# A change to a kernel

A Trainium2 kernel in raw Bass. Each change is traced through the code before it is run; then its result is given, and at the end why.

## The inputs

From the reference program:

~~~python
kernel_name = 'mk_gnn_preln_d4_gnn_r32_513a4c'
~~~

The reference program's inputs, by name, type and shape:

~~~text
x: float32 [3125, 128]
src: int32 [53125]
dst: int32 [53125]
edge_attr_128: float32 [53125, 128]
L0_gnn_Wq_w: float32 [128, 128]
L0_gnn_Wq_b: float32 [128]
L0_gnn_Wk_w: float32 [128, 128]
L0_gnn_Wk_b: float32 [128]
L0_gnn_Wv_w: float32 [128, 128]
L0_gnn_Wv_b: float32 [128]
L0_gnn_We_w: float32 [128, 128]
L0_gnn_We_b: float32 [128]
L0_gnn_a_w: float32 [1, 128]
L0_gnn_a_b: float32 [1]
L1_gnn_W: float32 [3, 128, 128]
L1_gnn_a_src: float32 [3, 128]
L1_gnn_a_dst: float32 [3, 128]
L1_gnn_b: float32 [3, 128]
L2_gnn_high_atts: float32 [1, 128]
L2_gnn_diff_atts: float32 [1, 128]
L3_gnn_W1: float32 [3, 128, 128]
L3_gnn_b1: float32 [3, 128]
L3_gnn_gamma: float32 [3, 128]
L3_gnn_beta: float32 [3, 128]
L3_gnn_bn_mean: float32 [3, 128]
L3_gnn_bn_var: float32 [3, 128]
L3_gnn_W2: float32 [3, 128, 128]
L3_gnn_b2: float32 [3, 128]
~~~

## The kernel

This version passes the check below. Parts that the changes do not touch are left out, as marked.

~~~python
import numpy as np
import concourse.bass as bass
from concourse import mybir
from contextlib import ExitStack
fp32 = mybir.dt.float32
bf16 = mybir.dt.bfloat16
fp16 = mybir.dt.float16
i32 = mybir.dt.int32
ALU = mybir.AluOpType
ACT = mybir.ActivationFunctionType
AX = mybir.AxisListType
N = 3125
E = 53125
D = 128
P = 128
NB = -(-N // P)
NP = NB * P
# ... lines 18 to 22 left out
EP = 125
ET = E // EP
GT = 5
EG = ET // GT
CT_TILES = 6
SUPER = P * CT_TILES
NSUP = -(-E // SUPER)
TAIL = E - (NSUP - 1) * SUPER
WIN = 56
GWIN = 50
SLOTS = 3
# ... lines 34 to 39 left out
def build(nc, T, out, stop=99):
    ctx = ExitStack()
    with ctx:
        stage_sems = []
        def sem(name):
            stage_sems.append(nc.alloc_semaphore(name=name))
            return stage_sems[-1]
# ... lines 47 to 50 left out
        def sb(scope, name, shape, dt):
            return scope.enter_context(nc.sbuf_tensor(name, shape, dt))
# ... lines 53 to 60 left out
        counts = sb(ctx, "counts", [P, NB, NP], bf16)
        ident = sb(ctx, "ident", [P, P], fp32)
        identb = sb(ctx, "identb", [P, P], bf16)
# ... lines 64 to 87 left out
        def tables():
            with ExitStack() as s:
                xN = sb(s, "t_x", [P, NB, D], fp32)
                hN = sb(s, "t_h", [P, NB, D], fp32)
# ... lines 92 to 106 left out
                with nc.Block() as block:
# ... lines 108 to 143 left out
                    def _(dve):
# ... lines 145 to 151 left out
                        for g in range(NG):
# ... lines 153 to 155 left out
                            nc.vector.tensor_tensor(
                                qkv[:, :, :, :].rearrange("p t b d -> p b t d"),
                                pQ[:, :, 0:3 * D].rearrange("p b (t d) -> p b t d", t=3),
                                brow[:, 0:3, :].unsqueeze(1).broadcast_to([P, GB, 3, D]), ALU.add).then_inc(q_sb, 1)
# ... lines 160 to 166 left out
                    def _(pe):
                        pe.wait_ge(id_made, 1)
                        pe.wait_ge(w_in, 16 * 7)
                        for k in range(3):
                            nc.tensor.transpose(pQ[:, 0, k * D:(k + 1) * D], wraw[:, k, :], ident[:, :]).then_inc(w_tr, 1)
                        pe.wait_ge(w_sb, 1)
                        pe.wait_ge(h_ready, 1)
                        for g in range(NG):
                            if g:
                                pe.wait_ge(tr_sb, g)
                            for k in range(GB):
                                nc.tensor.transpose(pT[:, k * P:(k + 1) * P], hN[:, g * GB + k, :], ident[:, :]).then_inc(tr, 1)
# ... lines 179 to 184 left out
        def edges():
            HB = [(0, 9), (9, 18), (18, NB)]
            QT = CT_TILES // 2
            QW = QT * P
            NT = NSUP * CT_TILES
            IN_INC = 16 * 4
            with ExitStack() as s:
                iota = sb(s, "e_iota", [P, NB * WIN], fp16)
                key = sb(s, "e_key", [P, NSUP, CT_TILES], fp32)
# ... lines 194 to 206 stand in the diff
                k_win = sb(s, "e_kwin", [P, 2, 3, D], bf16)
                weT = sb(s, "e_weT", [P, D], fp32)
                a_row = sb(s, "e_a", [P, D], fp32)
                a_bias = sb(s, "e_ab", [P, 1], fp32)
                idx = sb(s, "e_idx", [P, 4, QT], i32)
                idk = sb(s, "e_idk", [P, 4, QT], i32)
                dots = sb(s, "e_dots", [P, CT_TILES], fp32)
# ... lines 214 to 219 stand in the diff
                pC = pb(s, "e_pC", [P, 1536])
                pT = [pb(s, f"e_pT{q}", [P, 512]) for q in range(2)]
# ... lines 222 to 228 stand in the diff
                q_ready = [sem(f"e_q_ready{p}") for p in range(4)]
                k_ready = [sem(f"e_k_ready{p}") for p in range(4)]
                step = Chain("e_dve", nc.vector)
                full = NSUP - 1
                rows = TAIL // CT_TILES
                left = TAIL - rows * CT_TILES
                e_rows = T["edge_attr_128"]
                e_view = e_rows[0:full * SUPER, :].rearrange("(s p j) d -> p s j d", p=P, j=CT_TILES)
                s_view = s_dram[0:NSUP * SUPER].rearrange("(s p j) -> p s j", p=P, j=CT_TILES)
                with nc.Block() as block:
                    @block.sync
                    def _(sp):
                        sp.wait_ge(S["pad"], 2)
                        for name, to in (("src", src_i), ("dst", dst_i)):
                            v = T[name]
                            m = full * SUPER
                            sp.dma_start(to[:, 0:full, :], v[0:m].rearrange("(s p j) -> p s j", p=P, j=CT_TILES)).then_inc(S["idx_in"], 16)
                            sp.dma_start(to[0:rows, full, :], v[m:m + rows * CT_TILES].rearrange("(p j) -> p j", j=CT_TILES)).then_inc(S["idx_in"], 16)
                            sp.dma_start(to[rows:rows + 1, full, 0:left], v[m + rows * CT_TILES:E].unsqueeze(0)).then_inc(S["idx_in"], 16)
# ... lines 248 to 250 left out
                        sp.dma_start(a_row[:, :], T["L0_gnn_a_w"].broadcast_to([P, D])).then_inc(S["w_in"], 16)
                        sp.dma_start(a_bias[:, :], T["L0_gnn_a_b"].unsqueeze(0).broadcast_to([P, 1])).then_inc(S["w_in"], 16)
                        def load_window(i, par):
                            at = sp.value_load(win_i[0:1, bass.ds(i, 1)], min_val=0, max_val=NP - WIN)
                            sp.dma_start(k_win[0:WIN, par, :, :], k_parts[bass.ds(at, WIN), :, :]).then_inc(in_ready[par], 16)
                        def load(i, par):
                            sp.wait_ge(S["mm_done"], i * 2 + 2)
                            for p0, p1 in ((0, P // 2), (P // 2, P)):
                                sp.dma_start(e_in[p0:p1, par, :, :], e_view[p0:p1, bass.ds(i, 1), :, :].squeeze(1)).then_inc(in_ready[par], 16)
# ... lines 260 to 287 left out
                    def _(pool):
# ... lines 289 to 293 left out
                        pool.wait_ge(S["prep"], 2)
                        def gather(h, par, q, general):
                            i, g, slot = h * 2 + par, h * 4 + (par * 2 + q), par * 2 + q
                            pool.wait_ge(S["z_copied"], g + 3)
                            if general:
                                nc.gpsimd.tensor_copy(idk[:, slot, :], dst_i[:, bass.ds(i, 1), q * QT:(q + 1) * QT].squeeze(1))
                            nc.gpsimd.tensor_copy(idx[:, slot, :], src_i[:, bass.ds(i, 1), q * QT:(q + 1) * QT].squeeze(1)).then_inc(S["idx_ready"], 1)
                            pool.wait_ge(S["idx_ready"], g + 1)
                            pool.sem_inc(S["gate"], 1)
                            for k in range(QT):
                                nc.gpsimd.indirect_dma_start(out=z[:, slot, k, :], out_offset=None, in_=q_table,
                                                             in_offset=bass.IndirectOffsetOnAxis(ap=idx[:, slot, k:k + 1], axis=0),
                                                             compute_op=ALU.add).then_inc(q_ready[slot], 16)
                            if general:
                                pool.wait_ge(q_ready[slot], h * (16 * QT) + 16 * QT)
                                pool.sem_inc(S["gate"], 1)
                                for k in range(QT):
                                    nc.gpsimd.indirect_dma_start(out=z[:, slot, k, :], out_offset=None, in_=k_table,
                                                                 in_offset=bass.IndirectOffsetOnAxis(ap=idk[:, slot, k:k + 1], axis=0),
                                                                 compute_op=ALU.add).then_inc(k_ready[slot], 16)
# ... lines 314 to 322 left out
                            gathers(False)
                    @block.scalar
                    def _(act):
                        act.wait_ge(S["we_tr"], 1)
# ... lines 327 to 338 stand in the diff
                    @block.vector
                    def _(dve):
                        nc.vector.memset(src_i[:, full, :], 0).then_inc(S["pad"], 1)
# ... lines 342 to 358 stand in the diff
                        step(nc.vector.tensor_scalar(tmp, tmp, 0.0, None, ALU.is_ge))
                        step(nc.vector.tensor_tensor(good, good, tmp, ALU.mult))
                        step(nc.vector.tensor_scalar(dstf, dstf, float(N), None, ALU.is_lt))
                        step(nc.vector.tensor_tensor(good, good, dstf, ALU.mult))
                        step(nc.vector.tensor_tensor(key[:, :, :], key[:, :, :], good, ALU.mult))
                        step(nc.vector.tensor_scalar(key[:, :, :], key[:, :, :], 1.0, None, ALU.subtract))
                        step(nc.vector.tensor_tensor(dstf, dstf, good, ALU.subtract))
                        nc.vector.tensor_reduce(small[:, 0:1], dstf.rearrange("p s j -> p (s j)"), AX.X, ALU.max).then_inc(S["fl_r"], 1)
# ... lines 367 to 370 left out
                        nc.vector.scalar_tensor_tensor(win_p[:, :], flag[:, 0:1].broadcast_to([P, NSUP]), -2.0 * NP, win_p[:, :],
                                                       ALU.mult, ALU.add).then_inc(S["prep"], 1)
                        dve.wait_ge(S["prep"], 2)
                        dve.sem_inc(S["dot_done"], 4)
                        dve.sem_inc(S["stored"], 1)
                        dve.sem_inc(S["score"], 1)
                        def edge_loop(general):
                            def make_dst_oh(h, par):
                                i = h * 2 + par
                                dve.wait_ge(in_ready[par], h * IN_INC + IN_INC)
                                dve.wait_ge(S["mm_done"], i * 2 + 2)
                                nc.vector.tensor_scalar(dst_oh[0:WIN, par, :], dst_row[0:WIN, par, :], win_p[0:WIN, bass.ds(i, 1)], None,
                                                        ALU.is_equal).then_inc(S["doh_ready"], 1)
                            def make_oh(i, n):
                                dve.wait_ge(S["oh_used"], i * CT_TILES + n + 1)
                                nc.vector.tensor_scalar(lo_oh[:, n % SLOTS, :], iota[:, 0:P], lo[:, bass.ds(i, 1), n:n + 1].squeeze(1), None, ALU.is_equal)
                                nc.vector.tensor_scalar(key_oh[:, n % SLOTS, :], iota[:, :], key[:, bass.ds(i, 1), n:n + 1].squeeze(1), None,
# ... lines 388 to 399 stand in the diff
                                dve.wait_ge(ready[slot], h * (16 * QT) + 16 * QT)
                                v = z[:, slot, :, :].rearrange("p t d -> p (t d)")
                                nc.vector.scalar_tensor_tensor(v, v, SLOPE, v, ALU.mult, ALU.max).then_inc(S["own"], 1)
                                dve.wait_ge(S["own"], g + 1)
                                if q == 0:
                                    dve.wait_ge(S["score"], i + 1)
                                for k in range(QT):
                                    n = q * QT + k
                                    ins = nc.vector.tensor_tensor_reduce(out=z[:, slot, k, :], in0=z[:, slot, k, :], in1=a_row[:, :], scale=1.0,
                                                                         scalar=0.0, op0=ALU.mult, op1=ALU.add, accum_out=dots[:, n:n + 1])
                                ins.then_inc(S["dot_done"], 1)
# ... lines 411 to 438 stand in the diff
                        general = dve.value_load(flag[0:1, 0:1], min_val=0, max_val=1)
                        with dve.If(general > 0):
                            edge_loop(True)
# ... lines 442 to 444 left out
                        nc.vector.tensor_scalar(scores[0:EP, :], scores[0:EP, :], a_bias[0:EP, 0:1], None, ALU.add)
                    @block.tensor
                    def _(pe):
                        pe.sem_inc(S["mm_done"], 4)
                        pe.sem_inc(S["oh_used"], SLOTS)
                        pe.wait_ge(S["w_in"], 48)
                        nc.tensor.transpose(pT[0][:, 0:D], weT[:, :], ident[:, :]).then_inc(S["we_tr"], 1)
# ... lines 452 to 454 left out
                        nc.tensor.transpose(pS[0:1, 0:P], small[:, 0:1], ident[:, :]).then_inc(S["fl_t"], 1)
                        pe.wait_ge(S["fl_r"], 2)
                        nc.tensor.matmul(pS[:, P:P + 1], ones_row[0:1, :], small[0:1, 1:2], start=True, stop=True).then_inc(S["fl_b"], 1)
                        def group(h, par, q):
                            i, g = h * 2 + par, h * 4 + (par * 2 + q)
                            if q == 0:
                                pe.wait_ge(in_ready[par], h * IN_INC + IN_INC)
                            pe.wait_ge(S["eT_ready"], g + 1)
                            for k in range(QT):
# ... lines 464 to 470 stand in the diff
                                    ins = nc.tensor.matmul(pC[:, a * 512:a * 512 + (b1 - b0) * WIN], lo_oh[:, n % SLOTS, :],
                                                           key_oh[:, n % SLOTS, b0 * WIN:b1 * WIN], start=(n == 0), stop=(n == CT_TILES - 1), skip_group_check=True)
                                ins.then_inc(S["oh_used"], 1)
                            pe.wait_ge(S["eT_ready"], g + 3)
                            pe.wait_ge(S["doh_ready"], i + 1)
                            pe.wait_ge(S["z_copied"], g + 1)
                            for k in range(QT):
                                nc.tensor.matmul(pZ[q][:, k * P:(k + 1) * P], eT[:, q, k * P:(k + 1) * P], weT[:, :], start=(k == 0), stop=False,
                                                 skip_group_check=True)
# ... lines 480 to 484 left out
                            ins.then_inc(S["mm_done"], 1)
# ... lines 486 to 491 left out
        def general_counts(flag, iota, key, lo, src_i, dst_i, z, e_in, zeros, key_oh, lo_oh, small, pC, HB):
            NT = NSUP * CT_TILES
            hi, dstf, rel, good = (t[:, 2 * (k % 2):2 * (k % 2) + 2].rearrange("p a t d -> p (a t d)")[:, 0:NT] if t is z else
# ... lines 495 to 497 left out
            zero = zeros[:, 0, :]
            S = {n: sem(f"c_{n}") for n in ("made", "used", "zeroed", "stored", "own")}
# ... lines 500 to 502 left out
            with nc.Block() as block:
                @block.vector
                def _(dve):
                    with dve.If(dve.value_load(flag[0:1, 0:1], min_val=0, max_val=1) > 0):
# ... lines 507 to 516 left out
                        dve.sem_inc(S["own"], 1)
                        with dve.Fori(0, NP // GWIN) as w:
                            def own(n, ins):
# ... lines 520 to 528 left out
                            nc.vector.tensor_scalar(start, start, float(GWIN), None, ALU.add).then_inc(S["own"], 1)
# ... lines 530 to 539 left out
                            ins.then_inc(S["stored"], 1)
                @block.tensor
                def _(pe):
                    with pe.If(pe.value_load(flag[0:1, 0:1], min_val=0, max_val=1) > 0):
                        pe.wait_ge(S["zeroed"], 1)
                        pe.sem_inc(S["stored"], 1)
                        with pe.Fori(0, NP // GWIN) as w:
                            pe.wait_ge(S["stored"], w + 1)
                            for a, (b0, b1) in enumerate(HB):
                                nc.tensor.matmul(pC[:, a * 512:a * 512 + (b1 - b0) * GWIN], zero[:, 0:P], zero[:, 0:(b1 - b0) * GWIN], start=True, stop=False,
                                                 skip_group_check=True)
# ... lines 551 to 557 left out
        def edge_softmax(hN):
            HC = 25
            LS = 5
            with ExitStack() as s:
                dst_i = sb(s, "s_dst_i", [P, ET + 2], i32)
                dstF = sb(s, "s_dstF", [P, ET + 2], fp32)
                link = sb(s, "s_link", [P, ET + 1], fp32)
                pen = sb(s, "s_pen", [P, ET + 1], fp32)
                fwd = sb(s, "s_fwd", [P, ET], fp32)
                bwd = sb(s, "s_bwd", [P, ET], fp32)
                col = sb(s, "s_col", [P, 4], fp32)
# ... lines 569 to 591 stand in the diff
                    @block.sync
                    def _(sp):
                        sp.wait_ge(pad, 1)
                        sp.dma_start(dst_i[0:EP, 1:ET + 1], T["dst"].rearrange("(p j) -> p j", p=EP)).then_inc(idx_in, 16)
                        sp.dma_start(dst_i[1:EP, 0:1], T["dst"][ET - 1:E - ET:ET].unsqueeze(1), allow_slow_non_contiguous=True).then_inc(idx_in, 16)
                        sp.dma_start(dst_i[0:EP - 1, ET + 1:ET + 2], T["dst"][ET:E:ET].unsqueeze(1), allow_slow_non_contiguous=True).then_inc(idx_in, 16)
                    @block.gpsimd
                    def _(pool):
                        nc.gpsimd.iota(iota[:, :], pattern=[[1, P]], base=0, channel_multiplier=0,
# ... lines 601 to 606 stand in the diff
                        nc.vector.memset(dst_i[:, :], -1).then_inc(pad, 1)
                        dve.wait_ge(idx_in, 48)
                        v = slice(0, EP)
                        step(nc.vector.tensor_copy(dstF[v, :], dst_i[v, :]))
                        step(nc.vector.tensor_tensor(link[v, :], dstF[v, 0:ET + 1], dstF[v, 1:ET + 2], ALU.is_equal))
                        step(nc.vector.tensor_scalar(pen[v, :], link[v, :], BIG, BIG, ALU.mult, ALU.subtract))
                        step(nc.vector.tensor_reduce(col[v, 1:2], link[v, 0:ET], AX.X, ALU.min))
                        step(nc.vector.tensor_reduce(col[v, 2:3], link[v, 1:ET + 1], AX.X, ALU.min))
                        val = scores
                        for n, (back, kind) in enumerate(passes):
# ... lines 617 to 627 left out
                            nc.vector.tensor_scalar(col[v, 3:4], col[v, 3:4], BIG if kind == "max" else 1.0,
                                                    BIG if kind == "max" else 0.0, ALU.mult, ALU.subtract).then_inc(row_ready, 1)
# ... lines 630 to 637 left out
                            nc.vector.tensor_copy(rowc[0:1, 1, v], rowc[0:1, 0, 1:EP + 1] if back else rowc[0:1, 0, 0:EP]).then_inc(rc_ready, 1)
# ... lines 639 to 641 left out
                            if n == 1:
                                step(nc.vector.tensor_tensor(fwd[v, :], fwd[v, :], bwd[v, :], ALU.max))
                                nc.vector.tensor_tensor(scores[v, :], scores[v, :], fwd[v, :], ALU.subtract).then_inc(c_ready, 1)
# ... lines 645 to 649 left out
                        for k in range(3):
                            step(nc.vector.tensor_copy(alpha[v, k, :], fwd[v, :]))
                            if k < 2:
                                step(nc.vector.tensor_tensor(fwd[v, :], fwd[v, :], alpha[v, k, :], ALU.subtract))
                        step(nc.vector.tensor_scalar(dst_i[v, :], dst_i[v, :], P - 1, None, ALU.bitwise_and))
                        step(nc.vector.tensor_copy(lo[v, :], dst_i[v, 1:ET + 1]))
# ... lines 656 to 675 stand in the diff
                    def _(act):
                        act.wait_ge(c_ready, 1)
                        nc.scalar.activation(scores[0:EP, :], scores[0:EP, :], ACT.Exp).then_inc(c_ready, 1)
                    @block.tensor
                    def _(pe):
                        v = slice(0, EP)
                        for n in range(4):
                            pe.wait_ge(row_ready, n + 1)
                            nc.tensor.transpose(pR[0:1, 0:EP], col[v, 0:1], ident[v, v]).then_inc(row_t, 1)
                            nc.tensor.transpose(pR[0:1, P:P + EP], col[v, 3:4], ident[v, v]).then_inc(row_t, 1)
# ... lines 686 to 700 stand in the diff
                st = sb(s, f"{tag}_st", [P, 4, NB], fp32)
# ... lines 702 to 707 stand in the diff
                        if first:
                            sp.wait_ge(pad, 1)
                            load_x(sp, xN, x_in)
                            sp.dma_start(vN[:, :, :], node_view(v_table)).then_inc(x_in, 16)
                        else:
                            sp.dma_start(xN[:, :, :], node_view(x_dram)).then_inc(x_in, 16)
                        sp.wait_ge(x_new, 1)
                        if last:
                            sp.dma_start(out[0:FULL * P, :].rearrange("(b p) d -> p b d", p=P), xN[:, 0:FULL, :]).then_inc(x_out, 16)
                            sp.dma_start(out[FULL * P:N, :], xN[0:REST, FULL, :]).then_inc(x_out, 16)
                            sp.wait_ge(x_out, 32)
                        else:
                            sp.dma_start(node_view(x_dram), xN[:, :, :]).then_inc(x_out, 16)
                            sp.wait_ge(x_out, 16)
                    @block.scalar
                    def _(act):
                        if not last:
                            act.wait_ge(var_ready, 1)
# ... lines 726 to 731 stand in the diff
                            step(nc.vector.tensor_tensor(vN[:, :, :], vN[:, :, :], alpha_sum[:, :].unsqueeze(2).broadcast_to([P, NB, D]), ALU.mult))
                            add = vN
                        else:
                            dve.wait_ge(x_in, 16)
                            add = hN
                        nc.vector.tensor_tensor(xN[:, :, :], xN[:, :, :], add[:, :, :], ALU.add).then_inc(x_new, 1)
                        dve.wait_ge(x_new, 1)
                        if not last:
                            layernorm_relu(step, dve, xN, hN, vN, st, tag, var_ready, std_ready)
                            nc.vector.tensor_scalar(hN[:, :, :], hN[:, :, :], 0.0, None, ALU.max)
# ... lines 742 to 762 left out
        def gat(layer, hN):
            tag = f"g{layer}"
            wide = D + 2
            with ExitStack() as s:
# ... lines 767 to 869 left out
                with nc.Block() as block:
                    @block.scalar
                    def _(act):
                        def exponentials(c, par):
                            for b in range(NB):
                                if b == 0:
                                    act.wait_ge(S["r_ready"], c + 1)
                                last = b - SLOTS + NB if b >= SLOTS else max(x for x in range(NB) if x % SLOTS == b % SLOTS)
# ... lines 878 to 940 left out
                    def _(pe):
# ... lines 942 to 948 left out
                        def products(c, b):
                            pe.wait_ge(S["p_ready"], c * NB + b + 1)
                            for k in range(GB):
                                ins = nc.tensor.matmul(pO[:, bank_of(k, D + 1):bank_of(k, D + 1) + D + 1], e1[:, b % SLOTS, k * P:(k + 1) * P],
                                                       val[:, b, :], start=(b == 0 and k in (0, 3)), stop=(b == NB - 1), skip_group_check=True)
                            ins.then_inc(S["p_used"], 1)
# ... lines 955 to 968 left out
            S = {n: sem(f"{tag}x_{n}") for n in ("own", "ready", "turned", "reduced")}
# ... lines 970 to 998 left out
        def local_attention(hN):
            tag = "l2"
            WD = D + 1
            with ExitStack() as s:
# ... lines 1003 to 1005 left out
                parts = space[:, :].bitcast(bf16)[:, 0:3 * NB * WD].rearrange("p (b t w) -> p b t w", b=NB, t=3)
# ... lines 1007 to 1020 left out
                pC = pb(s, f"{tag}_pC", [P, 1024])
# ... lines 1022 to 1053 left out
        def one_shift(hN, tag, val, parts, turn, fin, al, A, rng, flag, pTurn, pO):
            WD = D + 1
# ... lines 1056 to 1058 left out
            with nc.Block() as block:
# ... lines 1060 to 1077 left out
                def _(dve):
                    with dve.If(dve.value_load(flag[0:1, 0:1], min_val=0, max_val=1) < 1):
# ... lines 1080 to 1092 left out
                        def finish(b, par):
                            def own(n, ins):
# ... lines 1095 to 1110 left out
                def _(pe):
                    with pe.If(pe.value_load(flag[0:1, 0:1], min_val=0, max_val=1) < 1):
                        pe.sem_inc(S["used"], 2)
                        def turned(b, g):
# ... lines 1115 to 1140 left out
        def own_shifts(hN, tag, val, acc, e2, ones, al, ap, amax, rng, flag, pA, pB, pC, pO):
# ... lines 1142 to 1147 left out
            with nc.Block() as block:
                @block.scalar
                def _(act):
                    with act.If(act.value_load(flag[0:1, 0:1], min_val=0, max_val=1) > 0):
                        act.sem_inc(S["e_ready"], 1)
                        act.sem_inc(S["tanh"], 1)
                        with act.Fori(0, NG) as c:
                            for b in range(NB):
                                if b == 0:
                                    act.wait_ge(S["r_ready"], c + 1)
                                last = b - SLOTS + NB if b >= SLOTS else max(x for x in range(NB) if x % SLOTS == b % SLOTS)
# ... lines 1159 to 1207 left out
                def _(pe):
                    with pe.If(pe.value_load(flag[0:1, 0:1], min_val=0, max_val=1) > 0):
                        def turned(b, c, bank):
# ... lines 1211 to 1245 left out
        def gin(hN):
# ... lines 1247 to 1250 left out
            with ExitStack() as s:
                hT = sb(s, "i_hT", [P, NP], fp32)
                parts = sb(s, "i_parts", [P, NB, 3, D], bf16)
# ... lines 1254 to 1263 left out
                flat = hN[:, :, :].rearrange("p b d -> p (b d)")
                with nc.Block() as block:
# ... lines 1266 to 1328 left out
                    def _(dve):
# ... lines 1330 to 1332 left out
                        nc.vector.tensor_scalar(cols[:, VAR], cols[:, VAR], EPS, None, ALU.add).then_inc(S["sd"], 1)
# ... lines 1334 to 1338 left out
                        nc.vector.tensor_tensor(cols[:, BETA], cols[:, BETA], cols[:, B1], ALU.add).then_inc(S["bn"], 1)
# ... lines 1340 to 1342 left out
                        for l in range(L):
# ... lines 1344 to 1351 left out
                            with dve.Fori(0, NP // W // 2) as i:
                                for k in range(2):
                                    v = hT[:, bass.ds(i * (2 * W) + k * W, W)]
                                    dve.wait_ge(S["agg"], i * 2 + (base + k + 1))
                                    nc.vector.tensor_tensor(v, pZ[k][:, 0:W], v, ALU.add).then_inc(S["z_ready"], 1)
                            for g in range(NG):
                                dve.wait_ge(S["tr"], (l + 1) * NG + g + 1)
                                nc.vector.tensor_copy(flat[:, g * CHUNK:(g + 1) * CHUNK], pT[:, 0:CHUNK]).then_inc(S["tr_used"], 1)
                            dve.wait_ge(S["tr_used"], (l + 2) * NG)
        tables()
        end_stage()
        if stop >= 2:
            edges()
# ... lines 1365 to 1373 stand in the diff
            end_stage()
_INS = ['x', 'src', 'dst', 'edge_attr_128', 'L0_gnn_Wq_w', 'L0_gnn_Wq_b', 'L0_gnn_Wk_w', 'L0_gnn_Wk_b', 'L0_gnn_Wv_w',
        'L0_gnn_Wv_b', 'L0_gnn_We_w', 'L0_gnn_We_b', 'L0_gnn_a_w', 'L0_gnn_a_b', 'L1_gnn_W', 'L1_gnn_a_src',
        'L1_gnn_a_dst', 'L1_gnn_b', 'L2_gnn_high_atts', 'L2_gnn_diff_atts', 'L3_gnn_W1', 'L3_gnn_b1', 'L3_gnn_gamma',
# ... lines 1378 to 1391 left out
~~~

## The check

Each version is built for the chip and then run in the instruction-level simulator with its race detector on. The run must end, and the outputs must be finite and agree with the reference within bounds. A version can fail by a data race, a semaphore race, a deadlock, NaN or inf, wrong values, a read of memory that it has not written, or a refusal by the build. The simulator fills memory that was never written with NaN and refuses most reads of bytes that still belong to an earlier tile.

## Change 1, to the kernel above

~~~diff
--- before.py
+++ after.py
@@ -194,13 +194,13 @@
                 lo = sb(s, "e_lo", [P, NSUP, CT_TILES], fp32)
                 src_i = sb(s, "e_srci", [P, NSUP, CT_TILES], i32)
                 win_i = sb(s, "e_wi", [P, NSUP], i32)
-                win_f = sb(s, "e_wf", [P, NSUP], fp32)
                 win_p = sb(s, "e_wp", [P, NSUP], fp32)
                 part = sb(s, "e_part", [P, 1], fp32)
                 key_oh = sb(s, "e_koh", [P, SLOTS, NB * WIN], bf16)
                 lo_oh = sb(s, "e_loh", [P, SLOTS, P], bf16)
                 e_in = sb(s, "e_e", [P, 2, CT_TILES, D], fp32)
                 eT = sb(s, "e_eT", [P, 2, QW], fp32)
+                win_f = eT[:, 1, QW - NSUP:QW]
                 z = sb(s, "e_z", [P, 4, QT, D], fp32)
                 dst_row = sb(s, "e_drow", [P, 2, SUPER], i32)
                 dst_oh = sb(s, "e_doh", [P, 2, SUPER], bf16)
@@ -214,6 +214,7 @@
                 small = sb(s, "e_small", [P, 4], fp32)
                 ones_row = sb(s, "e_ones", [1, P], fp32)
                 flag = sb(s, "e_flag", [P, 1], i32)
+                found = sb(s, "e_found", [P, NB * WIN], bf16)
                 dst_i = sb(s, "e_dsti", [P, NSUP, CT_TILES], i32)
                 dstf = z[:, 0:2, :, :].rearrange("p a t d -> p (a t d)")[:, 0:NT].rearrange("p (s j) -> p s j", s=NSUP)
                 tmp = z[:, 2:4, :, :].rearrange("p a t d -> p (a t d)")[:, 0:NT].rearrange("p (s j) -> p s j", s=NSUP)
@@ -222,7 +223,7 @@
                 pZ = [pb(s, f"e_pZ{q}", [P, 512]) for q in range(2)]
                 pS = pb(s, "e_pS", [P, 512])
                 names = ("pad", "idx_in", "w_in", "const", "we_tr", "we_sb", "prep", "fl_t", "fl_r", "fl_b", "gate", "tr_done", "eT_ready",
-                         "oh_ready", "oh_used", "doh_ready", "stored", "mm_done", "z_copied", "dot_done", "idx_ready", "own", "score", "out",
+                         "oh_ready", "oh_used", "doh_ready", "found", "stored", "mm_done", "z_copied", "dot_done", "idx_ready", "own", "score", "out",
                          "back")
                 S = {n: sem(f"e_{n}") for n in names}
                 in_ready = [sem(f"e_in_ready{p}") for p in range(2)]
@@ -327,12 +328,20 @@
                         nc.scalar.activation(weT[:, :], pT[0][:, 0:D], ACT.Copy).then_inc(S["we_sb"], 1)
                         act.sem_inc(S["eT_ready"], 2)
                         act.sem_inc(S["z_copied"], 2)
+                        act.sem_inc(S["found"], 1)
                         with act.Fori(0, NSUP // 2) as h:
                             for n in range(4):
                                 g, q = h * 4 + n, n % 2
                                 act.wait_ge(S["tr_done"], g + 1)
                                 act.wait_ge(S["mm_done"], g + 3)
                                 nc.scalar.activation(eT[:, q, :], pT[q][:, 0:QW], ACT.Copy).then_inc(S["eT_ready"], 1)
+                                if q == 1:
+                                    i = h * 2 + n // 2
+                                    act.wait_ge(S["oh_used"], i * CT_TILES + CT_TILES + SLOTS)
+                                    act.wait_ge(S["stored"], i + 1)
+                                    for a, (b0, b1) in enumerate(HB):
+                                        ins = nc.scalar.activation(found[:, b0 * WIN:b1 * WIN], pC[:, a * 512:a * 512 + (b1 - b0) * WIN], ACT.Copy)
+                                    ins.then_inc(S["found"], 1)
                                 act.wait_ge(S["mm_done"], g + 5)
                                 act.wait_ge(S["dot_done"], g + 1)
                                 nc.scalar.activation(z[:, n, :, :].rearrange("p t d -> p (t d)"), pZ[q][:, 0:QW], ACT.Copy).then_inc(S["z_copied"], 1)
@@ -342,17 +351,17 @@
                         nc.vector.memset(dst_i[:, full, :], NP - 1).then_inc(S["pad"], 1)
                         dve.wait_ge(S["idx_in"], 16 * 7)
                         dve.wait_ge(S["const"], 2)
-                        step(nc.vector.tensor_copy(win_f[:, :], win_i[:, :]))
-                        step(nc.vector.tensor_scalar(win_f[:, :], win_f[:, :], float(NP - WIN), None, ALU.min))
-                        nc.vector.tensor_copy(win_i[:, :], win_f[:, :]).then_inc(S["prep"], 1)
-                        step(nc.vector.tensor_scalar(win_p[:, :], win_f[:, :], part[:, 0:1], None, ALU.add))
+                        step(nc.vector.tensor_copy(win_f, win_i[:, :]))
+                        step(nc.vector.tensor_scalar(win_f, win_f, float(NP - WIN), None, ALU.min))
+                        nc.vector.tensor_copy(win_i[:, :], win_f).then_inc(S["prep"], 1)
+                        step(nc.vector.tensor_scalar(win_p[:, :], win_f, part[:, 0:1], None, ALU.add))
                         step(nc.vector.tensor_copy(dstf, dst_i[:, :, :]))
                         step(nc.vector.tensor_scalar(tmp.bitcast(i32), src_i[:, :, :], P - 1, None, ALU.bitwise_and))
                         step(nc.vector.tensor_copy(lo[:, :, :], tmp.bitcast(i32)))
                         step(nc.vector.tensor_copy(key[:, :, :], src_i[:, :, :]))
                         step(nc.vector.tensor_tensor(key[:, :, :], key[:, :, :], lo[:, :, :], ALU.subtract))
                         step(nc.vector.tensor_scalar(key[:, :, :], key[:, :, :], WIN / P, 1.0, ALU.mult, ALU.add))
-                        step(nc.vector.tensor_tensor(tmp, dstf, win_f[:, :].unsqueeze(2).broadcast_to([P, NSUP, CT_TILES]), ALU.subtract))
+                        step(nc.vector.tensor_tensor(tmp, dstf, win_f.unsqueeze(2).broadcast_to([P, NSUP, CT_TILES]), ALU.subtract))
                         step(nc.vector.tensor_tensor(key[:, :, :], key[:, :, :], tmp, ALU.add))
                         good = eT[:, :, :].rearrange("p a n -> p (a n)")[:, 0:NT].rearrange("p (s j) -> p s j", s=NSUP)
                         step(nc.vector.tensor_scalar(good, tmp, float(WIN), None, ALU.is_lt))
@@ -388,12 +397,10 @@
                                                         ALU.is_equal).then_inc(S["oh_ready"], 1)
                             def store(i):
                                 at = dve.value_load(win_i[0:1, bass.ds(i, 1)], min_val=0, max_val=NP - WIN)
-                                dve.wait_ge(S["oh_used"], i * CT_TILES + CT_TILES + SLOTS)
+                                dve.wait_ge(S["found"], i + 2)
                                 dve.wait_ge(S["stored"], i + 1)
-                                for a, (b0, b1) in enumerate(HB):
-                                    v = counts[:, b0:b1, bass.ds(at, WIN)]
-                                    ins = nc.vector.tensor_tensor(v, v, pC[:, a * 512:a * 512 + (b1 - b0) * WIN].rearrange("p (b w) -> p b w", w=WIN), ALU.add)
-                                ins.then_inc(S["stored"], 1)
+                                v = counts[:, :, bass.ds(at, WIN)]
+                                nc.vector.tensor_tensor(v, v, found[:, :].rearrange("p (b w) -> p b w", w=WIN), ALU.add).then_inc(S["stored"], 1)
                             def dot(h, par, q):
                                 i, g, slot = h * 2 + par, h * 4 + (par * 2 + q), par * 2 + q
                                 ready = k_ready if general else q_ready
@@ -411,28 +418,27 @@
                             def copy_scores(i):
                                 dve.wait_ge(S["dot_done"], i * 2 + 6)
                                 nc.vector.tensor_copy(scores[:, bass.ds(i * CT_TILES, CT_TILES)], dots[:, :]).then_inc(S["score"], 1)
-                            def supertile(h, par, first=False):
+                            def supertile(h, par, early=False):
                                 i = h * 2 + par
                                 before = (h, 0) if par else (h - 1, 1)
+                                make_dst_oh(h, par)
                                 for n in range(CT_TILES):
                                     make_oh(i, n)
-                                    if n == 0:
-                                        make_dst_oh(h, par)
-                                    if first:
-                                        continue
-                                    if n == 1:
+                                    if n == 2 and not (early and par == 0):
                                         store(i - 1)
-                                    if n == 3:
+                                    if n == 3 and not early:
+                                        dot(h - 1, par, 1)
+                                        copy_scores(i - 2)
+                                    if n == 5 and not (early and par == 0):
                                         dot(*before, 0)
-                                    if n == 5:
-                                        dot(*before, 1)
-                                        copy_scores(i - 1)
-                            supertile(0, 0, first=True)
-                            supertile(0, 1)
+                            supertile(0, 0, early=True)
+                            supertile(0, 1, early=True)
                             with dve.Fori(1, NSUP // 2) as h:
                                 supertile(h, 0)
                                 supertile(h, 1)
                             store(NSUP - 1)
+                            dot(NSUP // 2 - 1, 0, 1)
+                            copy_scores(NSUP - 2)
                             dot(NSUP // 2 - 1, 1, 0)
                             dot(NSUP // 2 - 1, 1, 1)
                             copy_scores(NSUP - 1)
@@ -464,7 +470,7 @@
                                 ins = nc.tensor.transpose(pT[q][:, k * P:(k + 1) * P], e_in[:, par, q * QT + k, :], ident[:, :])
                             ins.then_inc(S["tr_done"], 1)
                             if q == 0:
-                                pe.wait_ge(S["stored"], i + 1)
+                                pe.wait_ge(S["found"], i + 1)
                             for n in range(q * QT, (q + 1) * QT):
                                 pe.wait_ge(S["oh_ready"], i * CT_TILES + n + 1)
                                 for a, (b0, b1) in enumerate(HB):
@@ -569,23 +575,24 @@
                 carry = sb(s, "s_carry", [P, 2], fp32)
                 row = sb(s, "s_row", [1, 4, P], fp32)
                 rowc = sb(s, "s_rowc", [1, 2, P + 1], fp32)
-                alpha = sb(s, "s_alpha", [P, 3, ET], bf16)
                 lo = sb(s, "s_lo", [P, ET], fp32)
                 hi = sb(s, "s_hi", [P, ET], fp32)
                 iota = sb(s, "s_iota", [P, P], fp16)
                 iota25 = sb(s, "s_iota25", [P, NB], fp32)
-                lo_oh = sb(s, "s_lo_oh", [P, LS, P], bf16)
-                hi_oh = sb(s, "s_hi_oh", [P, HC, NB], bf16)
-                hi_al = sb(s, "s_hi_al", [P, 3, HC, NB], bf16)
+                alpha = sb(s, "s_alpha", [P, 3, ET], bf16)
+                lo_oh = sb(s, "s_lo_oh", [P, 2, LS, P], bf16)
+                hi_oh = sb(s, "s_hi_oh", [P, 2, HC, NB], bf16)
+                hi_al = sb(s, "s_hi_al", [P, 2, HC, 3, NB], bf16)
                 zero = sb(s, "s_zero", [P, P], bf16)
                 nodes = sb(s, "s_nodes", [P, 3, NB], fp32)
+                parts = sb(s, "s_parts", [3 * NB, P], fp32)
                 pR = pb(s, "s_pR", [P, 512])
                 pN = pb(s, "s_pN", [P, 512])
                 pX = pb(s, "s_pX", [P, 512])
                 idx_in, const, row_t, col_t = sem("s_idx_in"), sem("s_const"), sem("s_row_t"), sem("s_col_t")
                 row_ready, rc_ready, c_ready = sem("s_row_ready"), sem("s_rc"), sem("s_c")
                 hi_ready, lo_ready, hist = sem("s_hi_ready"), sem("s_lo_ready"), sem("s_hist")
-                own, pad, zeroed = sem("s_own"), sem("s_pad"), sem("s_zeroed")
+                own, pad, zeroed, turned = sem("s_own"), sem("s_pad"), sem("s_zeroed"), sem("s_turned")
                 step = Chain("s_dve", nc.vector)
                 passes = [(0, "max"), (1, "max"), (0, "sum"), (1, "sum")]
                 with nc.Block() as block:
@@ -601,6 +608,18 @@
                                        allow_small_or_imprecise_dtypes=True).then_inc(const, 1)
                         nc.gpsimd.iota(iota25[:, :], pattern=[[1, NB]], base=0, channel_multiplier=0,
                                        allow_small_or_imprecise_dtypes=True).then_inc(const, 1)
+                        def weigh(i, par):
+                            v = slice(0, EP)
+                            pool.wait_ge(own, i + 1)
+                            for k in range(3):
+                                ins = nc.gpsimd.tensor_tensor(hi_al[v, par, :, k, :], hi_oh[v, par, :, :],
+                                                              alpha[v, k, bass.ds(i * HC, HC)].unsqueeze(2).broadcast_to([EP, HC, NB]), ALU.mult)
+                            ins.then_inc(hi_ready, 1)
+                        weigh(0, 0)
+                        with pool.Fori(0, ET // HC // 2) as i:
+                            for par in range(2):
+                                pool.wait_ge(hist, i * (2 * HC // LS) + par * (HC // LS) + 2)
+                                weigh(i * 2 + par + 1, 1 - par)
                     @block.vector
                     def _(dve):
                         nc.vector.memset(zero[:, :], 0.0).then_inc(zeroed, 1)
@@ -656,20 +675,26 @@
                         step(nc.vector.tensor_tensor(hi[v, :], dstF[v, 1:ET + 1], lo[v, :], ALU.subtract))
                         step(nc.vector.tensor_scalar(hi[v, :], hi[v, :], 1.0 / P, None, ALU.mult))
                         dve.wait_ge(const, 2)
-                        dve.sem_inc(own, 1)
-                        with dve.Fori(0, ET // HC) as i:
-                            dve.wait_ge(hist, i * HC + LS)
-                            nc.vector.tensor_tensor(hi_oh[v, :, :], hi[v, bass.ds(i * HC, HC)].unsqueeze(2).broadcast_to([EP, HC, NB]),
+                        def make_hi(i, par):
+                            nc.vector.tensor_tensor(hi_oh[v, par, :, :], hi[v, bass.ds(i * HC, HC)].unsqueeze(2).broadcast_to([EP, HC, NB]),
                                                     iota25[v, :].unsqueeze(1).broadcast_to([EP, HC, NB]), ALU.is_equal).then_inc(own, 1)
-                            dve.wait_ge(own, i + 2)
-                            for k in range(3):
-                                nc.vector.tensor_tensor(hi_al[v, k, :, :], hi_oh[v, :, :],
-                                                        alpha[v, k, bass.ds(i * HC, HC)].unsqueeze(2).broadcast_to([EP, HC, NB]), ALU.mult).then_inc(hi_ready, 1)
-                            for j in range(HC):
-                                dve.wait_ge(hist, i * HC + j + 1)
-                                nc.vector.tensor_scalar(lo_oh[v, j % LS, :], iota[v, :], lo[v, bass.ds(i * HC + j, 1)], None, ALU.is_equal).then_inc(lo_ready, 1)
-                        dve.wait_ge(hist, ET + LS)
-                        step(nc.vector.tensor_copy(nodes[:, :, :], pN[:, 0:3 * NB].rearrange("p (k b) -> p k b", k=3)))
+                        def make_lo(i, u0):
+                            for u in range(HC // LS):
+                                dve.wait_ge(hist, i * (HC // LS) + u + 1)
+                                for j in range(u * LS, (u + 1) * LS):
+                                    ins = nc.vector.tensor_scalar(lo_oh[v, (u0 + u) % 2, j % LS, :], iota[v, :], lo[v, bass.ds(i * HC + j, 1)], None, ALU.is_equal)
+                                ins.then_inc(lo_ready, 1)
+                        make_hi(0, 0)
+                        with dve.Fori(0, ET // HC // 2) as i:
+                            for par in range(2):
+                                dve.wait_ge(hi_ready, i * 2 + par + 1)
+                                make_hi(i * 2 + par + 1, 1 - par)
+                                make_lo(i * 2 + par, par * (HC // LS))
+                        make_lo(ET // HC - 1, 0)
+                        dve.wait_ge(hist, ET // LS + 2)
+                        nc.vector.tensor_copy(parts[:, :], pN[0:3 * NB, 0:P]).then_inc(own, 1)
+                        dve.wait_ge(turned, 1)
+                        step(nc.vector.tensor_copy(nodes[:, :, :], pX[:, 0:3 * NB].rearrange("p (k b) -> p k b", k=3)))
                         step(nc.vector.tensor_tensor(nodes[:, 0, :], nodes[:, 0, :], nodes[:, 1, :], ALU.add))
                         step(nc.vector.tensor_tensor(alpha_sum[:, :], nodes[:, 0, :], nodes[:, 2, :], ALU.add))
                     @block.scalar
@@ -686,15 +711,24 @@
                             pe.wait_ge(rc_ready, n + 1)
                             nc.tensor.transpose(pR[v, 2 * P:2 * P + 1], rowc[0:1, 1, v], ident[0:1, 0:1]).then_inc(col_t, 1)
                         pe.wait_ge(zeroed, 1)
-                        nc.tensor.matmul(pN[:, 0:3 * NB], zero[:, :], zero[:, 0:3 * NB], start=True, stop=False, skip_group_check=True).then_inc(hist, LS)
-                        with pe.Fori(0, ET // HC) as i:
+                        nc.tensor.matmul(pN[0:3 * NB, 0:P], zero[:, 0:3 * NB], zero[:, :], start=True, stop=False, skip_group_check=True).then_inc(hist, 2)
+                        def products(i, par):
                             for j in range(HC):
-                                pe.wait_ge(lo_ready, i * HC + j + 1)
                                 if j == 0:
-                                    pe.wait_ge(hi_ready, i * 3 + 3)
-                                nc.tensor.matmul(pN[:, 0:3 * NB].rearrange("p (k b) -> p k b", k=3), lo_oh[v, j % LS, :], hi_al[v, :, j, :],
-                                                 start=False, stop=True, skip_group_check=True).then_inc(hist, 1)
-        def residual(tag, hN, first=False, last=False):
+                                    pe.wait_ge(hi_ready, i + 1)
+                                if j % LS == 0:
+                                    pe.wait_ge(lo_ready, i * (HC // LS) + j // LS + 1)
+                                ins = nc.tensor.matmul(pN[0:3 * NB, 0:P], hi_al[v, par, j, :, :].rearrange("p k b -> p (k b)"),
+                                                       lo_oh[v, (par * (HC // LS) + j // LS) % 2, j % LS, :], start=False, stop=True, skip_group_check=True)
+                                if j % LS == LS - 1:
+                                    ins.then_inc(hist, 1)
+                        with pe.Fori(0, ET // HC // 2) as i:
+                            products(i * 2, 0)
+                            products(i * 2 + 1, 1)
+                        products(ET // HC - 1, 0)
+                        pe.wait_ge(own, ET // HC + 1)
+                        nc.tensor.transpose(pX[:, 0:3 * NB], parts[:, :], ident[0:3 * NB, 0:3 * NB]).then_inc(turned, 1)
+        def residual(tag, hN, first=False, last=False, loops=None):
             with ExitStack() as s:
                 xN = sb(s, f"{tag}_x", [P, NB, D], fp32)
                 vN = sb(s, f"{tag}_v", [P, NB, D], fp32)
@@ -702,6 +736,8 @@
                 pad, x_in, x_new, x_out = (sem(f"{tag}_{n}") for n in ("pad", "x_in", "x_new", "x_out"))
                 var_ready, std_ready = sem(f"{tag}_var"), sem(f"{tag}_std")
                 step = Chain(f"{tag}_dve", nc.vector)
+                flat = counts[:, :, :].rearrange("p b n -> p (b n)")
+                own_block = NP + P
                 with nc.Block() as block:
                     @block.sync
                     def _(sp):
@@ -726,6 +762,11 @@
                             nc.scalar.activation(st[:, 0, :], st[:, 3, :], ACT.Sqrt).then_inc(std_ready, 1)
                     @block.vector
                     def _(dve):
+                        if loops is not None:
+                            v = flat[:, 0:(NB - 1) * own_block].rearrange("p (b n) -> p b n", n=own_block)[:, :, 0:P]
+                            nc.vector.tensor_tensor(v, v, identb[:, :].unsqueeze(1).broadcast_to([P, NB - 1, P]), loops)
+                            v = flat[:, (NB - 1) * own_block:NB * NP]
+                            nc.vector.tensor_tensor(v, v, identb[:, :], loops)
                         if first:
                             nc.vector.memset(xN[:, FULL, :], 0.0).then_inc(pad, 1)
                             dve.wait_ge(x_in, 48)
@@ -1365,9 +1406,9 @@
             end_stage()
         alpha_sum = sb(ctx, "alpha_sum", [P, NB], fp32)
         hN = sb(ctx, "hN", [P, NB, D], fp32)
-        stages = [lambda: edge_softmax(hN), lambda: residual("r0", hN, first=True),
+        stages = [lambda: edge_softmax(hN), lambda: residual("r0", hN, first=True, loops=ALU.add),
                   lambda: gat(0, hN), lambda: gat(1, hN), lambda: gat(2, hN),
-                  lambda: residual("r1", hN), lambda: local_attention(hN), lambda: residual("r2", hN),
+                  lambda: residual("r1", hN, loops=ALU.subtract), lambda: local_attention(hN), lambda: residual("r2", hN),
                   lambda: gin(hN), lambda: residual("r3", hN, last=True)]
         for stage in stages[0:max(0, stop - 2)]:
             stage()
~~~

### Trace

1. Hunks in order.
- win_f becomes a view of eT[:, 1, QW-NSUP:QW].
- found [P, 1400] bf16 and semaphore found are new.
- ACT copies pC into found.
- The prep lines use the win_f view.
- store adds found to counts.
- make_dst_oh, store, dot and copy_scores are rescheduled.
- PE waits on found in place of stored.
- In edge_softmax, lo_oh, hi_oh and hi_al are doubled, parts and turned are added, weigh runs on Pool, and the histogram is held transposed in pN[0:75, 0:128].
- residual gains loops, which adds identb to the diagonal of counts in r0 and subtracts it in r1.

2. Does win_f collide with good? NSUP = 70, QW = 384, NT = 420. In flat eT, win_f is 698..767 and good is 0..419, so they are disjoint. ACT's first eT write waits for tr_done >= 1. PE reaches those transposes only after `pe.wait_ge(S["fl_r"], 2)`, and fl_r counts the reduce that follows all these chained reads. The view is safe.

3. Space in edges, in bytes:
- iota 2800; key, lo, src_i 5040; win_i, win_p 560.
- key_oh 8400; lo_oh 768; e_in 6144; eT 3072; z 6144.
- dst_row 6144; dst_oh 3072; k_win 1536; weT, a_row 1024.
- small items 148; ones_row 512; found 2800; dst_i 1680.
- The sum is 49844. Outer: counts 160000, idents 768, scores about 1700, which gives 212312.

The Trainium skill's SBUF page gives 224 - 16 KiB = 212992. About 500 bytes remain before padding and unseen outer allocations, so the total is tight. Outer lines 53 to 60 and 64 to 87 are left out, so this is a risk and not a finding.

4. found handshake. It starts at 1. For tile i, ACT waits for oh_used >= 6i+9 (3 initial plus all 6(i+1) products) and stored >= i+1 (stores through i-1). It then reads three banks of 504, 504 and 392 columns and raises found to i+2. PE tile i waits for found >= i+1, so pC has been read before `start=(n == 0)`. store(i) waits for i+2, so both sides of pC and of found are ordered. Last trip: ACT at g=139 needs stored >= 70, given by store(68) in tile 69; store(69) then needs found >= 71, which ACT gives.

5. Does the DVE order deadlock? Tile 1 does dot g=0 at n=5. Tile 2 does g=1 and g=2; tile 3 does 3 and 4; tile i does 2i-3 and 2i-2. The epilogue does 137, 138 and 139, so all 140 run in order. copy_scores(i-2) needs dot_done 2i+2 = 4 + 2(i-1), which is exact. dot of tile i-1, q=0, needs score >= i, which copy_scores(i-2) has just supplied.
ACT's z copy of g=2i-1 needs dot_done >= 2i, meaning dots through 2i-5, issued in tile i-1. make_oh(i, 3) needs product (i, 0), hence found(i-1), hence store(i-2), issued in tile i-1. make_dst_oh(i) needs mm_done 2i+2, meaning tile i-2 has finished; its one-hots were made earlier. No cycle appears.

6. store operands: counts[:, :, ds(at, 56)] is [128, 25, 56], matching found. All are bf16 in SBUF. Legal for VectorE. One supertile's counts are small integers.

7. edge_softmax counts. ET/HC = 17 chunks and HC/LS = 5 groups each.
- own: make_hi runs for 0..16, giving 17; the parts copy gives 18, which PE awaits.
- hist: 2 from the zero matmul plus 85, giving 87 = ET//LS + 2.
- Pool weigh(m) waits for hist >= 2+5(m-1), so products(m-2) have finished with hi_al[m%2]. For m=16 (i=7, par=1) this is 77.
- make_hi(m) waits for hi_ready >= m, more than weigh(m-2) needs.
- make_lo group G waits for hist >= G+1, so group G-2 is complete; its slot parity (u0+u)%2 equals G%2, and G=80 is slot 0 on both sides.
- First trip: make_lo(0) at u=2 needs hist 3, from group 0, whose inputs hi_ready 1 and lo_ready 1 are already possible.

8. Shapes: lhsT [125, 75], rhs [125, 128], output [75, 128]. The zero matmul with start=True clears the three quadrants written, and later products accumulate there. The transpose takes [75, 128] with a 75 by 75 identity to pX [128, 75], viewed k by b as before. GpSimd touches only SBUF. The stage adds up to 33262 bytes beside hN and alpha_sum (12900) and the outer 162468, giving 208630; it fits by about 4,200 on that outer figure.

9. residual addressing. own_block = 3328, which is the row-block pitch 3200 plus 128. Twenty-four blocks cover flat 0..79871 and the last is 79872..79999, so exactly the 25 diagonal blocks gain identb. Both instructions touch disjoint bytes. identb was built in an earlier stage. No race or bounds fault.

10. Is the value right for the readers? Between r0 and r1 the stages are gat(0), gat(1) and gat(2), so all three see counts + I. After r1 the counts are restored for local_attention and gin. Which change in gat makes up for this? From the residual hunk, 726 moves to 762 (offset 36) and the hunk adds 5; the final hunk moves 1365 to 1406 (offset 41). No line between them, gat included, is altered. No earlier hunk removes a self-loop term either.

11. The previous gat passed with plain counts. If it supplies self edges itself, they are now counted twice. If the model wants none, one is added. With about 17 edges per node, the self weight is a sizeable part of each normalised sum, in three layers in succession. gat's use of counts is left out, so insensitivity (a mask test, or loose bounds) cannot be excluded.

12. The handshakes close. The certain numeric alteration is `nc.vector.tensor_tensor(v, v, ..., loops)` with ALU.add ahead of an unchanged gat, which forecasts finite but wrong values. The tight edge-stage space comes second, as only a possibility.

Verdict before the run: it gives wrong values (chance of passing: 30 in 100).

### Result

The version passed the check.

## Why change 1 passed

A near version failed with a data race:

~~~text
RaceCondition: Single-core race (core 0)
WRITE(s_hi_oh) without proper synchronization with prior op READ(s_hi_oh) which is DVE instruction #2169, but this WRITE is only synchronized with DVE instructions through #2166.
Prior Instruction I-2400 : DVE TensorTensor out=[dt.bfloat16@s_hi_al_set+50:[[3750, 125], [75, 25], [1, 25]]] in=[dt.bfloat16@s_hi_oh_set:[[625, 125], [1, 625]], dt.bfloat16@s_alpha_set+850:[[1275, 125], [1, 25], [0, 25]]] op=AluOpType.mult  update:S[s_hi_ready]++1
[cut]
~~~

From that version to this one (the hunks that bear on the fault; 4 others are left out):

~~~diff
--- before.py
+++ after.py
@@ -582,5 +582,5 @@
                 alpha = sb(s, "s_alpha", [P, 3, ET], bf16)
                 lo_oh = sb(s, "s_lo_oh", [P, 2, LS, P], bf16)
-                hi_oh = sb(s, "s_hi_oh", [P, HC, NB], bf16)
+                hi_oh = sb(s, "s_hi_oh", [P, 2, HC, NB], bf16)
                 hi_al = sb(s, "s_hi_al", [P, 2, HC, 3, NB], bf16)
                 zero = sb(s, "s_zero", [P, P], bf16)
@@ -609,4 +609,16 @@
                         nc.gpsimd.iota(iota25[:, :], pattern=[[1, NB]], base=0, channel_multiplier=0,
                                        allow_small_or_imprecise_dtypes=True).then_inc(const, 1)
+                        def weigh(i, par):
+                            v = slice(0, EP)
+                            pool.wait_ge(own, i + 1)
+                            for k in range(3):
+                                ins = nc.gpsimd.tensor_tensor(hi_al[v, par, :, k, :], hi_oh[v, par, :, :],
+                                                              alpha[v, k, bass.ds(i * HC, HC)].unsqueeze(2).broadcast_to([EP, HC, NB]), ALU.mult)
+                            ins.then_inc(hi_ready, 1)
+                        weigh(0, 0)
+                        with pool.Fori(0, ET // HC // 2) as i:
+                            for par in range(2):
+                                pool.wait_ge(hist, i * (2 * HC // LS) + par * (HC // LS) + 2)
+                                weigh(i * 2 + par + 1, 1 - par)
                     @block.vector
                     def _(dve):
@@ -665,11 +677,6 @@
                         dve.wait_ge(const, 2)
                         def make_hi(i, par):
-                            nc.vector.tensor_tensor(hi_oh[v, :, :], hi[v, bass.ds(i * HC, HC)].unsqueeze(2).broadcast_to([EP, HC, NB]),
+                            nc.vector.tensor_tensor(hi_oh[v, par, :, :], hi[v, bass.ds(i * HC, HC)].unsqueeze(2).broadcast_to([EP, HC, NB]),
                                                     iota25[v, :].unsqueeze(1).broadcast_to([EP, HC, NB]), ALU.is_equal).then_inc(own, 1)
-                            dve.wait_ge(own, i + 1)
-                            for k in range(3):
-                                ins = nc.vector.tensor_tensor(hi_al[v, par, :, k, :], hi_oh[v, :, :],
-                                                              alpha[v, k, bass.ds(i * HC, HC)].unsqueeze(2).broadcast_to([EP, HC, NB]), ALU.mult)
-                            ins.then_inc(hi_ready, 1)
                         def make_lo(i, u0):
                             for u in range(HC // LS):
@@ -681,5 +688,5 @@
                         with dve.Fori(0, ET // HC // 2) as i:
                             for par in range(2):
-                                dve.wait_ge(hist, i * (2 * HC // LS) + par * (HC // LS) + 2)
+                                dve.wait_ge(hi_ready, i * 2 + par + 1)
                                 make_hi(i * 2 + par + 1, 1 - par)
                                 make_lo(i * 2 + par, par * (HC // LS))
~~~

The passing order is most fragile in the reuse of `hi_oh`. `make_hi(m)` writes slot m%2 after `dve.wait_ge(hi_ready, i * 2 + par + 1)`, which is `hi_ready` >= m. That count means `weigh(0)` to `weigh(m-1)` have finished, including `weigh(m-2)`, the last reader of that slot. In the other direction, Pool waits `pool.wait_ge(own, i + 1)` before it reads the one-hot.

The near version had one `hi_oh`, and its multiplies ran on DVE. Before `make_hi(m)` it waited only for `hist` >= 2+5(m-1); for m = 1 that is `hist` >= 2, which the zero matmul alone gives and which says nothing of the multiplies of chunk 0. I-2400 reads `s_alpha_set+850` and writes `s_hi_al_set+50`: k = 2 of chunk 0, since 2*425 = 850. The conflicting write is very likely that of `make_hi(1, 1)`; the message does not print its instruction. DVE was known finished only through #2166, while the read is #2169.

The deciding rule is the message's, here for two DVE instructions: a write needs a wait or an explicit drain covering the earlier read, on the same engine too. `hi_al` is kept by `pool.wait_ge(hist, ...)`, now in front of `weigh`.

The diagonal `loops` edit also passes the bounds. How `gat` uses `counts` is left out.

On a chip. No chip run of this version is shown, and a pass in the simulator leaves that open.

The trace in hindsight. Step 12 went wrong. It called `tensor_tensor(v, v, ..., loops)` with `ALU.add` a certain numeric alteration ahead of an unchanged gat, which is true of `counts`, but from it forecast wrong outputs, although step 11 had just said that gat's use of `counts` is left out and insensitivity could not be excluded. What was assumed without checking is that gat weights its sums by the added diagonal, and that the model wants no added self edge there. The printed code shows only that `counts` changes in r0 and is restored by `ALU.subtract` in r1; it shows no reader in gat, so neither a fault nor its absence follows from it. The pass shows only that outputs stay within bounds.

Step 7 reached the right protection but closed it in half a line: `hi_ready` >= m is "more than weigh(m-2) needs". It did not say that a single `hi_oh` would need `weigh(m-1)` itself, nor that the `hist` wait alone would not cover that read. The space totals, 212312 and 208630, recount correctly on the trace's outer figure, and the possible space fault of step 3 did not occur.

To carry over. When a one-hot buffer is doubled and its reader moves to another engine, check which reader's completion the writer's wait counts, since progress of a later consumer can leave the newest read uncovered. Do not turn a certain change of stored values into a forecast of wrong outputs when the lines that read them are not printed.
